# Vector-engine row statistics and root seed: waits on dve_c moved from the producing instruction to the consuming stage, and the stage counts re-derived

A Trainium2 kernel in raw Bass, reviewed for correctness before it was run.

## The reference

~~~python
import numpy as np
import jax
import jax.numpy as jnp
def _softmax(x, axis=-1):
    return jax.nn.softmax(x, axis=axis)
def _gelu(x):
    return jax.nn.gelu(x, approximate=True)
def _silu(x):
    return jax.nn.silu(x)
def _sigmoid(x):
    return jax.nn.sigmoid(x)
def _layernorm(x, axis=-1, eps=1e-05):
    m = jnp.mean(x, axis=axis, keepdims=True)
    v = jnp.var(x, axis=axis, keepdims=True)
    return (x - m) / jnp.sqrt(v + eps)
def _scatter_add(tgt, idx, src, axis=0):
    return tgt.at[idx].add(src)
def _segment_sum(src, seg, n):
    return jax.ops.segment_sum(src, seg, n)
kernel_name = 'mk_adj_preln_d1_adj_r2_fe6a57'
def setup_inputs(seed: int=0):
    np.random.seed(seed)
    _w = jnp.asarray
    def _rec_inputs():
        import jax
        import jax.numpy as jnp
        _gk = jax.random.key(seed)
        x = -1.003e-05 + 0.01 * jax.random.normal(jax.random.fold_in(_gk, 1), (8192, 128), jnp.float32)
        _w = (1.0 + jnp.arange(8192, dtype=jnp.float32)) ** (-0.5)
        _w = _w / _w.mean()
        _pij = jnp.clip(0.00195312 * _w[:, None] * _w[None, :], 0.0, 1.0)
        _a = jax.random.uniform(jax.random.fold_in(_gk, 2), (8192, 8192)) < _pij
        adj = _a.astype(jnp.int32)
        return (x, adj)
    x, adj = _rec_inputs()
    def _L0_gnn_setup():
        import jax, jax.numpy as jnp
        import numpy as np
        EPS = 1e-07
        MAX_NORM = 1.0 - 0.001
        ALPHA = 0.2
        NEG_INF = -9000000000000000.0
        def _proj(x, max_norm=MAX_NORM):
            norm = jnp.clip(jnp.linalg.norm(x, axis=-1, keepdims=True), EPS)
            return jnp.where(norm > max_norm, x / norm * max_norm, x)
        def _logmap0(x):
            norm = jnp.clip(jnp.linalg.norm(x, axis=-1, keepdims=True), EPS, 1.0 - EPS)
            return jnp.arctanh(norm) * x / norm
        def _expmap0(v):
            norm = jnp.clip(jnp.linalg.norm(v, axis=-1, keepdims=True), EPS)
            return jnp.tanh(norm) * v / norm
        key = jax.random.key(seed)
        k1, k2, k3 = jax.random.split(key, 3)
        N, D = (6144, 128)
        x = jax.random.normal(k1, (N, D), dtype=jnp.float32) * 0.01
        adj = jax.random.randint(k2, (N, N), 0, 2, dtype=jnp.int32)
        a = jax.random.normal(k3, (2 * D, 1), dtype=jnp.float32) * 0.2
        a = _proj(a, 0.9)
        return {'x': x, 'adj': adj, 'a': a}
    _L0_gnn_all = _L0_gnn_setup()
    _L0_gnn_in = {k: v for k, v in _L0_gnn_all.items() if k in ('a',)}
    del _L0_gnn_all
    return {'x': x, 'adj': adj, 'L0_gnn_a': _L0_gnn_in['a']}
def reference(x, adj, L0_gnn_a):
    import jax
    import jax.numpy as jnp
    def _L0_gnn_ref(x, adj, a):
        import jax, jax.numpy as jnp
        import numpy as np
        EPS = 1e-07
        MAX_NORM = 1.0 - 0.001
        ALPHA = 0.2
        NEG_INF = -9000000000000000.0
        def _proj(x, max_norm=MAX_NORM):
            norm = jnp.clip(jnp.linalg.norm(x, axis=-1, keepdims=True), EPS)
            return jnp.where(norm > max_norm, x / norm * max_norm, x)
        def _logmap0(x):
            norm = jnp.clip(jnp.linalg.norm(x, axis=-1, keepdims=True), EPS, 1.0 - EPS)
            return jnp.arctanh(norm) * x / norm
        def _expmap0(v):
            norm = jnp.clip(jnp.linalg.norm(v, axis=-1, keepdims=True), EPS)
            return jnp.tanh(norm) * v / norm
        D = a.shape[0] // 2
        x_tan = _logmap0(x)
        wh1 = x_tan @ a[:D]
        wh2 = x_tan @ a[D:]
        e = jax.nn.leaky_relu(wh1 + wh2.T, ALPHA)
        scores = jnp.where(adj > 0, e, NEG_INF)
        attention = jax.nn.softmax(scores, axis=1)
        x_tan_prime = attention @ x_tan
        return _proj(_expmap0(x_tan_prime))
    h = jnp.maximum(_layernorm(x, axis=-1), 0.0)
    x = x + _L0_gnn_ref(h, adj, L0_gnn_a)
    return x
_drawn_inputs = setup_inputs
def setup_inputs(seed=0):
    import zlib
    import numpy as np
    out = dict(_drawn_inputs(seed))
    spreads = {}
    factors = {}
    for name, (base, spread) in spreads.items():
        noise = np.random.default_rng([zlib.crc32(name.encode()), seed]).standard_normal(out[name].shape)
        drawn = base * np.exp(spread * noise) if base else spread * noise
        out[name] = jnp.asarray(drawn.astype(out[name].dtype))
    for name, factor in factors.items():
        out[name] = (out[name] * factor).astype(out[name].dtype)
    return out
~~~

## The kernel before

This version passed the check below.

~~~python
from contextlib import ExitStack
import concourse.bass as bass
from concourse import mybir
from concourse.bass import ds
ALU = mybir.AluOpType
ACT = mybir.ActivationFunctionType
AX_X = mybir.AxisListType.X
F32 = mybir.dt.float32
BF16 = mybir.dt.bfloat16
I32 = mybir.dt.int32
RMAX = bass.bass_isa.ReduceOp.max
P = 128
def gat_kernel(nc: bass.Bass, x: bass.AP, adj: bass.AP, att: bass.AP, out: bass.AP,
               a8_dram: bass.AP, brow_dram: bass.AP):
    N, D = x.shape
    NT = N // P
    R = 4
    BLK = R * P
    NB = N // BLK
    QW = 2048
    NQ = N // QW
    SQ = QW // P
    ST = N // P
    ORDER = [NQ - 1] + list(range(NQ - 1))
    DV = D + 1
    SLOPE = 0.2
    UP = 1.0 - SLOPE
    LN_EPS = 1e-5
    EPS = 1e-7
    NMAX = 1.0 - 2.0 ** -23
    MAX_NORM = 1.0 - 0.001
    BSC = 2.0 ** -24
    MARGIN = 60.0
    CH = 8
    NCH = NT // CH
    VA = 3
    VD = NT - VA * R * (NQ - 1)
    LEAD = 4
    LAG = 1
    SIGN_AT = [62, 2, 5, 9, 13, 17, 20, 24, 28, 32, 36, 40, 44, 47, 50, 54]
    MAX_AT = [1] + [j + 3 for j in SIGN_AT[1:]]
    STATS_AT = 58
    SAVE_AT, SQUARE_AT, TANH_AT = 6, 16, 40
    DEN_AT, SEED_AT, NORM_AT, GAIN_AT = 9, 22, 34, 46
    CONSTANTS = (0.5, 1.5)
    C_HALF, C_3HALF = range(2)
    ROOT_MAGIC = 0x5F3759DF
    TINY = 1e-30
    assert NB * BLK == N and D == P and ST % 4 == 0 and len(SIGN_AT) == NQ * R and NB % 2 == 0
    with ExitStack() as ctx:
        def sb(name, shape, dt=F32):
            return ctx.enter_context(nc.sbuf_tensor(name, shape, dt))
        def psum(name, shape, dt=F32):
            return ctx.enter_context(nc.psum_tensor(name, shape, dt))
        def sem(name):
            return ctx.enter_context(nc.semaphore(name))
        adj_sb = sb("adj_sb", [P, R, QW], I32)
        s_sb = sb("s_sb", [P, (NQ + 1) * R * QW], BF16)
        v = sb("v", [P, NT, DV])
        brow = sb("brow", [P, N], BF16)
        junk = sb("junk", [P, QW], BF16)
        a8row = sb("a8row", [P, 2 * BLK])
        t_sb = sb("t_sb", [P, 4, BLK])
        p_sb = sb("p_sb", [P, 4, BLK])
        diag = sb("diag", [P, 2 * BLK], BF16)
        fdiag = sb("fdiag", [P, BLK])
        musum = sb("musum", [P, DV])
        ident = sb("ident", [P, P])
        identb = sb("identb", [P, P], BF16)
        ones = sb("ones", [P, P])
        half = sb("half", [P, 2])
        avec = sb("avec", [P, 2])
        bns = sb("bns", [P, NT, 6])
        st = sb("st", [P, 16, NT])
        a8 = sb("a8", [P, NT])
        nb8 = sb("nb8", [P, NT])
        bias = sb("bias", [P, NT])
        mx = sb("mx", [P, 4])
        mxg = sb("mxg", [P, 4])
        glob = sb("glob", [P, 6])
        tr_a = sb("tr_a", [NT, P])
        tr_b = sb("tr_b", [NT, P], BF16)
        pm = sb("pm", [P, R, NQ])
        rs = sb("rs", [P, 6, R])
        acc_sb = sb("acc_sb", [P, R, DV])
        xb = sb("xb", [P, R, D])
        ob = sb("ob", [P, R, D])
        vb = sb("vb", [P, R, D])
        fs = sb("fs", [P, 12, R])
        sq = sb("sq", [P, R, D])
        con = sb("con", [P, 2, R])
        aoff = st[:, 5, :]
        u_t = s_sb[:, 0:2 * N].bitcast(F32)
        junk_p = p_sb[:, 0:2, :].rearrange("p k c -> p (k c)").bitcast(BF16)
        bnu = ob.rearrange("p r d -> p (r d)")[:, 0:6 * NT].rearrange("p (t k) -> p t k", k=6)
        mb = [psum(f"mb{i}", [P, 512]) for i in range(4)]
        acc = psum("acc", [P, 4 * 512])
        ab_ps = acc[:, 0:2 * NT].rearrange("p (t k) -> p t k", k=2)
        mu_ps = acc[:, 512:512 + DV]
        tr_ps = acc[:, 1024:1024 + 2 * P]
        x_in = [sem(f"x_in{i}") for i in range(NCH)]
        a_in = sem("a_in")
        adj_in = [sem(f"adj_in{r}") for r in range(R)]
        consts = sem("consts")
        v_ones = sem("v_ones")
        mean_ok = sem("mean_ok")
        stats_ok = sem("stats_ok")
        sqrt_ok = sem("sqrt_ok")
        relu_act = sem("relu_act")
        relu_dve = sem("relu_dve")
        norm_ok = sem("norm_ok")
        ut_ps = sem("ut_ps")
        ut_sb = sem("ut_sb")
        ab_ok = sem("ab_ok")
        log_in = sem("log_in")
        log_ok = sem("log_ok")
        fac_ok = sem("fac_ok")
        v_dve = sem("v_dve")
        v_act = sem("v_act")
        mu_ok = sem("mu_ok")
        mx_ok = sem("mx_ok")
        mxg_ok = sem("mxg_ok")
        rows_in = sem("rows_in")
        rows_ps = sem("rows_ps")
        rows_sb = sem("rows_sb")
        rows_out = sem("rows_out")
        brow_in = [sem(f"brow_in{q}") for q in range(NQ)]
        a8_in = sem("a8_in")
        dve_c = sem("dve_c")
        pool_c = sem("pool_c")
        signs = sem("signs")
        rowmax = sem("rowmax")
        diag_ok = sem("diag_ok")
        fdiag_ok = sem("fdiag_ok")
        flag_used = sem("flag_used")
        d_ok = sem("d_ok")
        masked = sem("masked")
        t_ok = sem("t_ok")
        exp_ok = sem("exp_ok")
        pv_ok = sem("pv_ok")
        acc_out = sem("acc_out")
        rden_ok = sem("rden_ok")
        vb_ok = sem("vb_ok")
        ss_ok = sem("ss_ok")
        seed_ok = sem("seed_ok")
        root_ok = sem("root_ok")
        inv_ok = sem("inv_ok")
        gain_ok = sem("gain_ok")
        tanh_in = sem("tanh_in")
        tanh_ok = sem("tanh_ok")
        xb_in = sem("xb_in")
        ob_ok = sem("ob_ok")
        out_ok = sem("out_ok")
        x_view = x.rearrange("(t p) d -> p t d", p=P)
        block = ctx.enter_context(nc.Block())
        def signs_of(q, r, parity):
            c = (q + (parity if q == NQ - 1 else 0)) * (R * QW) + r * QW
            return s_sb[:, c:c + QW]
        def vd(t):
            return v[:, t, 0:D]
        @block.sync
        def _(sp):
            for c in range(NCH):
                sp.dma_start(v[:, c * CH:(c + 1) * CH, 0:D],
                             x_view[:, c * CH:(c + 1) * CH, :]).then_inc(x_in[c], 16)
                if c == 0:
                    for k in range(2):
                        sp.dma_start(avec[:, k:k + 1], att[k * P:(k + 1) * P, :]).then_inc(a_in, 16)
            def load_item(b, k, r, wait):
                if wait is not None:
                    sp.wait_ge(signs, wait)
                q = (k + NQ - 1) % NQ
                sp.dma_start(adj_sb[:, r, :], adj[ds(b * BLK + r * P, P), ds(q * QW, QW)]
                             ).then_inc(adj_in[r], 16)
            for r in range(R):
                load_item(0, 0, r, None)
            for r in range(R):
                load_item(0, 1, r, r + 1)
            sp.wait_ge(rows_sb, 2)
            sp.dma_start(brow_dram.rearrange("(t p) -> t p", p=P), tr_b[:, :]).then_inc(rows_out, 16)
            sp.wait_ge(rows_out, 16)
            def load_brow(q):
                sp.dma_start(brow[:, q * QW:(q + 1) * QW],
                             brow_dram[q * QW:(q + 1) * QW].partition_broadcast(P)).then_inc(brow_in[q], 16)
            load_brow(ORDER[0])
            sp.dma_start(a8_dram.rearrange("(t p) -> t p", p=P), tr_a[:, :]).then_inc(rows_out, 16)
            load_brow(ORDER[1])
            for k in range(2, NQ):
                load_brow(ORDER[k])
                for r in range(R):
                    load_item(0, k, r, R * k + r - R + 1)
            sp.wait_ge(rows_out, 32)
            sp.dma_start(a8row[:, 0:BLK], a8_dram[0:BLK].partition_broadcast(P)).then_inc(a8_in, 16)
            def items(b):
                with sp.Fori(0, NQ) as k:
                    for r in range(R):
                        load_item(b, k, r, k * R + b * (R * NQ) + (r - R + 1))
                if not (isinstance(b, int) and b == 1):
                    sp.wait_ge(t_ok, (b - 1) * ST)
                sp.dma_start(a8row[:, ds(b % 2 * BLK, BLK)],
                             a8_dram[ds(b * BLK, BLK)].partition_broadcast(P)).then_inc(a8_in, 16)
            def rows(t, b):
                return t[ds(b * BLK, BLK), :].rearrange("(r p) d -> p r d", p=P)
            def load_x(b):
                sp.dma_start(xb[:, :, :], rows(x, b)).then_inc(xb_in, 16)
            def store(b):
                sp.wait_ge(ob_ok, b + 1)
                sp.dma_start(rows(out, b), ob[:, :, :]).then_inc(out_ok, 16)
            items(1)
            load_x(0)
            items(2)
            with sp.Fori(3, NB) as b:
                store(b - 3)
                load_x(b - 2)
                items(b)
            for b in range(NB - 3, NB):
                store(b)
                if b + 1 < NB:
                    load_x(b + 1)
            sp.wait_ge(out_ok, 16 * NB)
        @block.gpsimd
        def _(pool):
            nc.gpsimd.memset(ident[:, :], 0.0).then_inc(pool_c, 1)
            nc.gpsimd.memset(ones[:, :], 1.0).then_inc(vb_ok, 1)
            nc.gpsimd.memset(half[:, 0:1], 0.5)
            nc.gpsimd.memset(half[:, 1:2], -0.5)
            pool.wait_ge(pool_c, 1)
            nc.gpsimd.affine_select(out=ident[:, :], in_=ident[:, :], compare_op=ALU.not_equal, fill=1.0,
                                    base=0, pattern=[[-1, P]], channel_multiplier=1).then_inc(pool_c, 1)
            pool.wait_ge(pool_c, 2)
            nc.gpsimd.tensor_copy(identb[:, :], ident[:, :]).then_inc(consts, 1)
            nc.gpsimd.memset(v[:, :, D:DV], 1.0).then_inc(v_ones, 1)
            for c, value in enumerate(CONSTANTS):
                last = nc.gpsimd.memset(con[:, c, :], value)
            last.then_inc(pool_c, 1)
            pool.wait_ge(mx_ok, 1)
            nc.gpsimd.partition_all_reduce(mxg[:, 0:3], mx[:, 0:3], P, RMAX).then_inc(mxg_ok, 1)
            pool.wait_ge(pool_c, 3)
            G = nc.gpsimd
            dyn = {"base": 3}
            def chain(ins, n):
                ins.then_inc(pool_c, 1)
                pool.wait_ge(pool_c, dyn["base"] + n)
            def over_rows(small):
                return small.unsqueeze(2).broadcast_to([P, R, D])
            def over_tiles(square):
                return square.unsqueeze(1).broadcast_to([P, R, P])
            def diagonals(b, nth):
                pool.wait_ge(d_ok, nth)
                if not (isinstance(nth, int) and nth == 1):
                    pool.wait_ge(flag_used, b)
                half_of = diag[:, ds(b % 2 * BLK, BLK)].rearrange("p (r c) -> p r c", c=P)
                G.tensor_tensor(half_of, over_tiles(identb[:, :]), over_rows(rs[:, 4, :]), ALU.mult
                                ).then_inc(diag_ok, 1)
                G.tensor_tensor(fdiag[:, :].rearrange("p (r c) -> p r c", c=P), over_tiles(ident[:, :]),
                                over_rows(rs[:, 3, :]), ALU.mult).then_inc(fdiag_ok, 1)
            def weighted(done):
                pool.wait_ge(rden_ok, done)
                G.tensor_tensor(vb[:, :, :], acc_sb[:, :, 0:D], over_rows(fs[:, 0, :]), ALU.mult
                                ).then_inc(vb_ok, 1)
            def root(done):
                y, w = fs[:, 4, :], fs[:, 3, :]
                pool.wait_ge(seed_ok, done)
                chain(G.tensor_tensor(fs[:, 1, :], fs[:, 2, :], con[:, C_HALF, :], ALU.mult), 1)
                for k in range(3):
                    chain(G.tensor_tensor(w, y, y, ALU.mult), 4 * k + 2)
                    chain(G.tensor_tensor(w, w, fs[:, 1, :], ALU.mult), 4 * k + 3)
                    chain(G.tensor_tensor(w, con[:, C_3HALF, :], w, ALU.subtract), 4 * k + 4)
                    chain(G.tensor_tensor(y, y, w, ALU.mult), 4 * k + 5)
                G.tensor_tensor(fs[:, 5, :], fs[:, 2, :], y, ALU.mult).then_inc(root_ok, 1)
            ROOT_L, FIN_L = 13, 1
            def finish(done, n0):
                pool.wait_ge(gain_ok, done)
                if not (isinstance(done, int) and done == 1):
                    pool.wait_ge(out_ok, 16 * (done - 1))
                chain(G.tensor_tensor(ob[:, :, :], vb[:, :, :], over_rows(fs[:, 10, :]), ALU.mult), n0 + 1)
                pool.wait_ge(xb_in, 16 * done)
                G.tensor_tensor(ob[:, :, :], ob[:, :, :], xb[:, :, :], ALU.add).then_inc(ob_ok, 1)
            def output(done):
                weighted(done)
                root(done)
                finish(done, ROOT_L)
            diagonals(0, 1)
            diagonals(1, 2)
            output(1)
            diagonals(2, 3)
            base, per = 3 + ROOT_L + FIN_L, ROOT_L + FIN_L
            with pool.Fori(2, NB - 1) as done:
                dyn["base"] = (done - 2) * per + base
                output(done)
                diagonals(done + 1, done + 2)
            for done in (NB - 1, NB):
                dyn["base"] = 3 + (done - 1) * per
                output(done)
        @block.scalar
        def _(act):
            def sign(b, k, r, parity):
                q = ORDER[k]
                act.wait_ge(adj_in[r], b * (16 * NQ) + 16 * (k + 1))
                if not isinstance(b, int) or b > 1 or (b == 1 and k > 0):
                    act.wait_ge(masked, (b - 1) * ST + SQ * k)
                if not (isinstance(b, int) and b == 0) and r == 0 and k <= 1:
                    act.wait_ge(rowmax, b * (R * NQ))
                nc.scalar.activation(signs_of(q, r, parity), adj_sb[:, r, :], ACT.Sign, bias=half[:, 1:2]
                                     ).then_inc(signs, 1)
            def exp_step(b, j):
                act.wait_ge(t_ok, b * ST + (j + 1))
                if j >= 4 or not (isinstance(b, int) and b == 0):
                    act.wait_ge(pv_ok, b * ST + (j - 3))
                nc.scalar.activation(p_sb[:, j % 4, :], t_sb[:, j % 4, :], ACT.Exp, bias=bias[:, j:j + 1]
                                     ).then_inc(exp_ok, 1)
            def save_acc(b):
                act.wait_ge(pv_ok, b * ST + ST)
                act.wait_ge(vb_ok, b + 1)
                a = acc[:, ds(b % 2 * 1024, 1024)].rearrange("p (k w) -> p k w", w=512)[:, :, 0:2 * DV]
                for k in range(2):
                    nc.scalar.activation(acc_sb[:, 2 * k:2 * k + 2, :], a[:, k, :].rearrange(
                        "p (r d) -> p r d", d=DV), ACT.Copy).then_inc(acc_out, 1)
            def squares(done):
                act.wait_ge(vb_ok, done + 1)
                for r in range(R):
                    nc.scalar.activation(sq[:, r, :], vb[:, r, :], ACT.Square, accum_out=fs[:, 11, r:r + 1]
                                         ).then_inc(ss_ok, 1)
            def tanh(done):
                act.wait_ge(tanh_in, done)
                nc.scalar.activation(fs[:, 7, :], fs[:, 6, :], ACT.Tanh).then_inc(tanh_ok, 1)
            def act_block(b, parity, items, ahead, finish):
                for j in range(ST):
                    if items and j in SIGN_AT[1:]:
                        n = SIGN_AT.index(j)
                        sign(b + 1, n // R, n % R, 1 - parity)
                    if ahead and j == SIGN_AT[0]:
                        sign(b + 2, 0, 0, parity)
                    if finish and j == SAVE_AT:
                        save_acc(b - 1)
                    if finish and j == SQUARE_AT:
                        squares(b)
                    if finish and j == TANH_AT:
                        tanh(b)
                    exp_step(b, j)
            act.wait_ge(consts, 1)
            nc.scalar.activation(glob[:, 5:6], half[:, 0:1], ACT.Sqrt).then_inc(sqrt_ok, 1)
            for c in range(NCH + 1):
                for t in range(c * CH, min((c + 1) * CH, NT)):
                    if t == c * CH:
                        act.wait_ge(mean_ok, c + 1)
                    if t % 4 != 3:
                        nc.scalar.activation(vd(t), vd(t), ACT.Relu, bias=st[:, 6, t:t + 1]).then_inc(relu_act, 1)
                if c == NCH - 1:
                    act.wait_ge(stats_ok, 1)
                    nc.scalar.activation(st[:, 4, :], st[:, 3, :], ACT.Sqrt).then_inc(sqrt_ok, 1)
                for g in range(max(c - 1, 0) * CH // 4, c * CH // 4):
                    act.wait_ge(ut_ps, g + 1)
                    nc.scalar.activation(u_t[:, g * 512:(g + 1) * 512], mb[g % 4][:, :], ACT.Copy
                                         ).then_inc(ut_sb, 1)
                    if g == NT // 4 - 4:
                        act.wait_ge(norm_ok, 1)
                        nc.scalar.activation(st[:, 8, :], st[:, 7, :], ACT.Sqrt).then_inc(sqrt_ok, 1)
                    if g == NT // 4 - 3:
                        act.wait_ge(log_in, 1)
                        nc.scalar.activation(st[:, 11, :], st[:, 10, :], ACT.Ln).then_inc(log_ok, 1)
                    if g >= NT // 4 - R:
                        sign(0, 0, g - (NT // 4 - R), 0)
            act.wait_ge(rows_ps, 1)
            nc.scalar.activation(tr_b[:, :], tr_ps[0:NT, P:2 * P], ACT.Copy).then_inc(rows_sb, 1)
            nc.scalar.activation(tr_a[:, :], tr_ps[0:NT, 0:P], ACT.Copy).then_inc(rows_sb, 1)
            act.wait_ge(ab_ok, 1)
            for k in range(1, NQ):
                for r in range(R):
                    sign(0, k, r, 0)
                    for t in range(VD + VA * (R * k + r - R), VD + VA * (R * k + r - R + 1)):
                        nc.scalar.activation(vd(t), vd(t), ACT.Copy, scale=st[:, 13, t:t + 1]).then_inc(v_act, 1)
            sign(1, 0, 0, 1)
            act_block(0, 0, True, True, False)
            with act.Fori(0, NB // 2 - 2) as pair:
                b = pair * 2 + 1
                act_block(b, 1, True, True, True)
                act_block(b + 1, 0, True, True, True)
            act_block(NB - 3, 1, True, True, True)
            act_block(NB - 2, 0, True, False, True)
            act_block(NB - 1, 1, False, False, True)
            save_acc(NB - 1)
            squares(NB)
            tanh(NB)
        @block.vector
        def _(dve):
            links = [0]
            def link(ins):
                links[0] += 1
                ins.then_inc(dve_c, 1)
                dve.wait_ge(dve_c, links[0])
            V = nc.vector
            for c in range(NCH + 1):
                cs = slice(c * CH, (c + 1) * CH)
                if c < NCH:
                    dve.wait_ge(x_in[c], 16)
                    for t in range(c * CH, (c + 1) * CH):
                        last = V.bn_stats(bns[:, t, :], vd(t))
                    link(last)
                    link(V.tensor_tensor(st[:, 0, cs], bns[:, cs, 1], bns[:, cs, 4], ALU.add))
                    V.tensor_scalar(st[:, 6, cs], st[:, 0, cs], -0.5, None, ALU.mult).then_inc(mean_ok, 1)
                    dve.wait_ge(mean_ok, c + 1)
                    for t in range(c * CH + 3, (c + 1) * CH, 4):
                        V.tensor_scalar(vd(t), vd(t), st[:, 6, t:t + 1], 0.0, ALU.add, ALU.max
                                        ).then_inc(relu_dve, 1)
                else:
                    link(V.tensor_tensor(st[:, 1, :], bns[:, :, 1], bns[:, :, 4], ALU.subtract))
                    link(V.tensor_tensor(st[:, 2, :], bns[:, :, 2], bns[:, :, 5], ALU.add))
                    link(V.tensor_tensor(st[:, 1, :], st[:, 1, :], st[:, 1, :], ALU.mult))
                    link(V.tensor_scalar(st[:, 2, :], st[:, 2, :], 1.0 / D, LN_EPS, ALU.mult, ALU.add))
                    V.scalar_tensor_tensor(st[:, 3, :], st[:, 1, :], 0.25, st[:, 2, :], ALU.mult, ALU.add
                                           ).then_inc(stats_ok, 1)
                if c > 0:
                    for t in range((c - 1) * CH, c * CH):
                        if t % 4 == 0:
                            dve.wait_ge(relu_act, (t // 4 + 1) * 3)
                            dve.wait_ge(relu_dve, t // 4 + 1)
                        last = V.bn_stats(bnu[:, t, :], vd(t))
            link(last)
            link(V.tensor_tensor(st[:, 0, :], bnu[:, :, 1], bnu[:, :, 1], ALU.mult))
            link(V.tensor_tensor(st[:, 1, :], bnu[:, :, 4], bnu[:, :, 4], ALU.mult))
            link(V.tensor_tensor(st[:, 2, :], bnu[:, :, 2], bnu[:, :, 5], ALU.add))
            link(V.tensor_tensor(st[:, 0, :], st[:, 0, :], st[:, 1, :], ALU.add))
            V.scalar_tensor_tensor(st[:, 7, :], st[:, 0, :], D / 2.0, st[:, 2, :], ALU.mult, ALU.add
                                   ).then_inc(norm_ok, 1)
            dve.wait_ge(sqrt_ok, 2)
            link(V.reciprocal(st[:, 5, :], st[:, 4, :]))
            dve.wait_ge(sqrt_ok, 3)
            link(V.tensor_tensor(st[:, 8, :], st[:, 8, :], st[:, 5, :], ALU.mult))
            link(V.tensor_scalar(st[:, 8, :], st[:, 8, :], EPS, NMAX, ALU.max, ALU.min))
            link(V.tensor_scalar(st[:, 9, :], st[:, 8, :], -1.0, 1.0, ALU.mult, ALU.add))
            link(V.reciprocal(st[:, 9, :], st[:, 9, :]))
            V.scalar_tensor_tensor(st[:, 10, :], st[:, 8, :], 1.0, st[:, 9, :], ALU.add, ALU.mult
                                   ).then_inc(log_in, 1)
            link(V.tensor_tensor(st[:, 12, :], st[:, 8, :], st[:, 8, :], ALU.mult))
            link(V.tensor_scalar(st[:, 13, :], st[:, 12, :], 1.0 / 13, 1.0 / 11, ALU.mult, ALU.add))
            for k in (9, 7, 5, 3, 1):
                link(V.tensor_tensor(st[:, 13, :], st[:, 13, :], st[:, 12, :], ALU.mult))
                link(V.tensor_scalar(st[:, 13, :], st[:, 13, :], 1.0 / k, None, ALU.add))
            link(V.reciprocal(st[:, 9, :], st[:, 8, :]))
            dve.wait_ge(log_ok, 1)
            link(V.scalar_tensor_tensor(st[:, 14, :], st[:, 11, :], 0.5, st[:, 9, :], ALU.mult, ALU.mult))
            link(V.tensor_scalar(st[:, 15, :], st[:, 8, :], 0.2, None, ALU.is_lt))
            link(V.tensor_tensor(st[:, 13, :], st[:, 13, :], st[:, 14, :], ALU.subtract))
            link(V.tensor_tensor(st[:, 13, :], st[:, 13, :], st[:, 15, :], ALU.mult))
            link(V.tensor_tensor(st[:, 13, :], st[:, 13, :], st[:, 14, :], ALU.add))
            link(V.tensor_tensor(st[:, 13, :], st[:, 13, :], st[:, 5, :], ALU.mult))
            dve.wait_ge(ab_ok, 1)
            V.scalar_tensor_tensor(a8[:, :], ab_ps[:, :, 0], UP, st[:, 13, :], ALU.mult, ALU.mult)
            link(V.tensor_tensor(st[:, 1, :], ab_ps[:, :, 1], st[:, 13, :], ALU.mult))
            link(V.tensor_scalar(st[:, 2, :], st[:, 1, :], -1.0, None, ALU.mult))
            V.tensor_reduce(mx[:, 0:1], a8[:, :], AX_X, ALU.max)
            V.tensor_reduce(mx[:, 1:2], st[:, 1, :], AX_X, ALU.max)
            V.tensor_reduce(mx[:, 2:3], st[:, 2, :], AX_X, ALU.max).then_inc(mx_ok, 1)
            V.tensor_scalar(nb8[:, :], st[:, 1, :], -UP, None, ALU.mult)
            dve.wait_ge(mxg_ok, 1)
            link(V.tensor_scalar(glob[:, 1:2], mxg[:, 2:3], -1.0, -1.0, ALU.mult, ALU.add))
            V.tensor_scalar(st[:, 3, :], st[:, 1, :], glob[:, 1:2], BSC, ALU.subtract, ALU.mult
                            ).then_inc(rows_in, 1)
            link(V.tensor_tensor(glob[:, 5:6], mxg[:, 0:1], mxg[:, 1:2], ALU.add))
            link(V.scalar_tensor_tensor(glob[:, 3:4], mxg[:, 1:2], SLOPE, glob[:, 5:6], ALU.mult, ALU.max))
            link(V.tensor_scalar(glob[:, 0:1], glob[:, 3:4], MARGIN, None, ALU.add))
            link(V.tensor_tensor(glob[:, 4:5], glob[:, 0:1], glob[:, 1:2], ALU.subtract))
            V.tensor_scalar(aoff, a8[:, :], -1.0, glob[:, 4:5], ALU.mult, ALU.add)
            V.scalar_tensor_tensor(glob[:, 2:3], glob[:, 1:2], -SLOPE, glob[:, 0:1], ALU.mult, ALU.add)
            V.tensor_scalar(bias[:, :], st[:, 1, :], glob[:, 0:1], None, ALU.subtract)
            for t in range(VD):
                last = V.tensor_scalar(vd(t), vd(t), st[:, 13, t:t + 1], None, ALU.mult)
            last.then_inc(v_dve, 1)
            def row_max(k, r, parity, product=junk[:, :]):
                q = ORDER[k]
                V.tensor_tensor_reduce(product, signs_of(q, r, parity), brow[:, q * QW:(q + 1) * QW], 1.0,
                                       -1.0, ALU.mult, ALU.max, pm[:, r, q:q + 1]).then_inc(rowmax, 1)
            dyn = {"base": None}
            def chain(ins, n):
                ins.then_inc(dve_c, 1)
                dve.wait_ge(dve_c, dyn["base"] + n)
            STATS_L, SEED_L = 2, 1
            def row_stats(b, nth, stage, n0):
                if stage == 0:
                    dve.wait_ge(rowmax, nth * (R * NQ))
                    if not (isinstance(nth, int) and nth == 1):
                        dve.wait_ge(fdiag_ok, b)
                    chain(V.tensor_reduce(rs[:, 0, :], pm[:, :, :], AX_X, ALU.max), n0 + 1)
                if stage == 1:
                    V.scalar_tensor_tensor(rs[:, 1, :], rs[:, 0, :], -1.0 / BSC, aoff[:, ds(b * R, R)],
                                           ALU.mult, ALU.add)
                    V.tensor_scalar(rs[:, 3, :], rs[:, 0, :], 0.0, None, ALU.is_le)
                    chain(V.tensor_scalar(rs[:, 2, :], rs[:, 0, :], -SLOPE / BSC, glob[:, 2:3],
                                          ALU.mult, ALU.add), n0 + 2)
                if stage == 2:
                    V.tensor_tensor(rs[:, 4, :], rs[:, 1, :], rs[:, 2, :], ALU.min).then_inc(d_ok, 1)
            def step(b, j):
                dve.wait_ge(masked, b * ST + (j + 1))
                if j >= 4 or not (isinstance(b, int) and b == 0):
                    dve.wait_ge(exp_ok, b * ST + (j - 3))
                V.scalar_tensor_tensor(t_sb[:, j % 4, :], a8row[:, ds(b % 2 * BLK, BLK)], nb8[:, j:j + 1],
                                       mb[j % 4][:, :], ALU.max, ALU.add).then_inc(t_ok, 1)
            def fin_den(done):
                dve.wait_ge(acc_out, done * 2 + 4)
                V.reciprocal(fs[:, 0, :], acc_sb[:, :, D]).then_inc(rden_ok, 1)
            def fin_seed(done, n0):
                dve.wait_ge(ss_ok, done * R)
                chain(V.tensor_scalar(fs[:, 2, :], fs[:, 11, :], TINY, None, ALU.max), n0 + 1)
                V.tensor_scalar(fs[:, 4, :].bitcast(I32), fs[:, 2, :].bitcast(I32), -0.5, float(ROOT_MAGIC),
                                ALU.mult, ALU.add).then_inc(seed_ok, 1)
            def fin_norm(done):
                dve.wait_ge(root_ok, done)
                V.tensor_scalar(fs[:, 6, :], fs[:, 5, :], EPS, None, ALU.max).then_inc(tanh_in, 1)
                V.tensor_scalar(fs[:, 8, :], fs[:, 4, :], 1.0 / EPS, None, ALU.min).then_inc(inv_ok, 1)
            def fin_gain(done):
                dve.wait_ge(tanh_ok, done)
                dve.wait_ge(inv_ok, done)
                V.scalar_tensor_tensor(fs[:, 10, :], fs[:, 7, :], MAX_NORM, fs[:, 8, :], ALU.min, ALU.mult
                                       ).then_inc(gain_ok, 1)
            def dve_block(b, parity, items, finish):
                n = 0
                for j in range(ST):
                    if j == 0:
                        dve.wait_ge(a8_in, b * 16 + 16)
                    if items and j in MAX_AT:
                        k = MAX_AT.index(j)
                        dve.wait_ge(signs, (b + 1) * (R * NQ) + (k + 1))
                        dve.wait_ge(rowmax, (b + 1) * (R * NQ) + k)
                    step(b, j)
                    if items and j in MAX_AT:
                        row_max(k // R, k % R, 1 - parity)
                    if finish and j == DEN_AT:
                        fin_den(b)
                    if finish and j == SEED_AT:
                        fin_seed(b, n)
                        n += SEED_L
                    if finish and j == NORM_AT:
                        fin_norm(b)
                    if finish and j == GAIN_AT:
                        fin_gain(b)
                    if items and STATS_AT <= j < STATS_AT + 3:
                        row_stats(b + 1, b + 2, j - STATS_AT, n)
                if items:
                    n += STATS_L
                return n
            for k in range(NQ):
                dve.wait_ge(brow_in[ORDER[k]], 16)
                for r in range(R):
                    dve.wait_ge(signs, R * k + r + 1)
                    if R * k + r >= 2:
                        dve.wait_ge(rowmax, R * k + r - 1)
                    row_max(k, r, 0, (junk[:, :], junk_p)[r % 2])
            dyn["base"] = links[0]
            for stage in range(3):
                row_stats(0, 1, stage, 0)
            dve.wait_ge(mu_ok, 1)
            V.tensor_copy(musum[:, :], mu_ps).then_inc(acc_out, 4)
            dyn["base"] = links[0] + STATS_L
            n = dve_block(0, 0, True, False)
            base, per = dyn["base"] + n, STATS_L + SEED_L
            with dve.Fori(0, NB // 2 - 1) as pair:
                b = pair * 2 + 1
                dyn["base"] = (b - 1) * per + base
                assert dve_block(b, 1, True, True) == per
                dyn["base"] = (b - 1) * per + (base + per)
                dve_block(b + 1, 0, True, True)
            dyn["base"] = (NB - 2) * per + base
            n = dve_block(NB - 1, 1, False, True)
            fin_den(NB)
            fin_seed(NB, n)
            fin_norm(NB)
            fin_gain(NB)
        @block.tensor
        def _(pe):
            T = nc.tensor
            pe.wait_ge(consts, 1)
            pe.wait_ge(a_in, 32)
            for g in range(NT // 4 + 2):
                if g < NT // 4:
                    pe.wait_ge(relu_act, 3 * g + 3)
                    pe.wait_ge(relu_dve, g + 1)
                    if g >= 4:
                        pe.wait_ge(ut_sb, g - 3)
                    for k in range(4):
                        last = T.transpose(mb[g % 4][:, k * P:(k + 1) * P], vd(4 * g + k), ident[:, :])
                    last.then_inc(ut_ps, 1)
                if g >= 2:
                    pe.wait_ge(ut_sb, g - 1)
                    for t in range(4 * (g - 2), 4 * (g - 1)):
                        last = T.matmul(ab_ps[:, t, :], u_t[:, t * P:(t + 1) * P], avec[:, :],
                                        start=True, stop=True)
            last.then_inc(ab_ok, 1)
            pe.wait_ge(rows_in, 1)
            T.transpose(tr_ps[0:NT, 0:P], a8[:, :], ident[:, :])
            T.transpose(tr_ps[0:NT, P:2 * P], st[:, 3, :], ident[:, :]).then_inc(rows_ps, 1)
            pe.wait_ge(v_dve, 1)
            pe.wait_ge(v_ones, 1)
            for t in range(NT):
                if t >= VD:
                    pe.wait_ge(v_act, t - VD + 1)
                last = T.matmul(mu_ps, ones[:, :], v[:, t, :], start=(t == 0), stop=(t == NT - 1))
            last.then_inc(mu_ok, 1)
            def transpose_step(j, parity, free):
                if free is not None:
                    pe.wait_ge(t_ok, free)
                for r in range(R):
                    last = T.matmul(mb[j % 4][:, r * P:(r + 1) * P],
                                    signs_of(j // SQ, r, parity)[:, j % SQ * P:(j % SQ + 1) * P],
                                    diag[:, parity * BLK + r * P:parity * BLK + (r + 1) * P],
                                    start=True, stop=True)
                last.then_inc(masked, 1)
            def sums_of(r, parity):
                c = parity * 1024 + (r // 2) * 512 + (r % 2) * DV
                return acc[:, c:c + DV]
            def product_step(b, j, parity):
                pe.wait_ge(exp_ok, b * ST + (j + 1))
                for r in range(R):
                    last = T.matmul(sums_of(r, parity), p_sb[:, j % 4, r * P:(r + 1) * P], v[:, j, :],
                                    start=False, stop=True, skip_group_check=True)
                last.then_inc(pv_ok, 1)
            def open_block(b, parity):
                pe.wait_ge(fdiag_ok, b + 1)
                pe.wait_ge(acc_out, b * 2 + 2)
                for r in range(R):
                    last = T.matmul(sums_of(r, parity), fdiag[:, r * P:(r + 1) * P], musum[:, :],
                                    start=(r % 2 == 0), stop=True, skip_group_check=True)
                last.then_inc(flag_used, 1)
            def pe_block(b, parity, first=False, last_block=False):
                open_block(b, parity)
                for j in range(ST):
                    if j + LEAD < ST:
                        transpose_step(j + LEAD, parity, b * ST + (j + 1))
                    elif not last_block:
                        if j + LEAD == ST:
                            pe.wait_ge(diag_ok, b + 2)
                        transpose_step(j + LEAD - ST, 1 - parity, b * ST + (j + 1))
                    if j >= LAG:
                        product_step(b, j - LAG, parity)
                    elif not first:
                        product_step(b - 1, j - LAG + ST, 1 - parity)
            pe.wait_ge(acc_out, 4)
            pe.wait_ge(diag_ok, 1)
            for j in range(LEAD):
                transpose_step(j, 0, None)
            pe_block(0, 0, first=True)
            with pe.Fori(0, NB // 2 - 1) as pair:
                pe_block(pair * 2 + 1, 1)
                pe_block(pair * 2 + 2, 0)
            pe_block(NB - 1, 1, last_block=True)
            for j in range(ST - LAG, ST):
                product_step(NB - 1, j, 1)
def kernel(x, adj, L0_gnn_a):
    import numpy as _np
    import concourse.bacc as _bacc
    from concourse import mybir as _mybir
    from concourse.bass_utils import run_bass_kernel_spmd as _run
    nc = _bacc.Bacc("TRN2", target_bir_lowering=False, num_devices=1)
    arrays, args = {}, []
    for name, value in (("x", x), ("adj", adj), ("att", L0_gnn_a)):
        a = _np.ascontiguousarray(value)
        arrays[f"in_{name}_dram"] = a
        args.append(nc.dram_tensor(f"in_{name}_dram", a.shape, _mybir.dt.from_np(a.dtype), kind="ExternalInput").ap())
    n, d = arrays["in_x_dram"].shape
    args.append(nc.dram_tensor("out_0_dram", (n, d), _mybir.dt.float32, kind="ExternalOutput").ap())
    args.append(nc.dram_tensor("a8_rows_dram", (n,), _mybir.dt.float32, kind="Internal").ap())
    args.append(nc.dram_tensor("b_rows_dram", (n,), _mybir.dt.bfloat16, kind="Internal").ap())
    gat_kernel(nc, *args)
    r = _run(nc, [arrays], core_ids=[0])
    return r.results[0]["out_0_dram"]
~~~

## The change

The Vector stream used to wait on its own `dve_c` straight after each statistics or seed instruction that increments it, so it sat idle until that result had landed. The change splits the work into stages placed at consecutive steps j. Each stage waits for the previous one only when its result is needed, so a full `step` runs in between. `fin_seed` becomes two stages at `SEED_AT` and `SEED_AT + 1`, and `row_stats` keeps its three stages with the waits moved into stages 1 and 2. The offsets into `dve_c` are fixed per block so that the loop totals stay as they were.

~~~diff
--- before.py
+++ after.py
@@ -471,25 +471,24 @@
                 q = ORDER[k]
                 V.tensor_tensor_reduce(product, signs_of(q, r, parity), brow[:, q * QW:(q + 1) * QW], 1.0,
                                        -1.0, ALU.mult, ALU.max, pm[:, r, q:q + 1]).then_inc(rowmax, 1)
             dyn = {"base": None}
-            def chain(ins, n):
-                ins.then_inc(dve_c, 1)
-                dve.wait_ge(dve_c, dyn["base"] + n)
             STATS_L, SEED_L = 2, 1
             def row_stats(b, nth, stage, n0):
                 if stage == 0:
                     dve.wait_ge(rowmax, nth * (R * NQ))
                     if not (isinstance(nth, int) and nth == 1):
                         dve.wait_ge(fdiag_ok, b)
-                    chain(V.tensor_reduce(rs[:, 0, :], pm[:, :, :], AX_X, ALU.max), n0 + 1)
+                    V.tensor_reduce(rs[:, 0, :], pm[:, :, :], AX_X, ALU.max).then_inc(dve_c, 1)
                 if stage == 1:
+                    dve.wait_ge(dve_c, dyn["base"] + (n0 + 1))
                     V.scalar_tensor_tensor(rs[:, 1, :], rs[:, 0, :], -1.0 / BSC, aoff[:, ds(b * R, R)],
                                            ALU.mult, ALU.add)
                     V.tensor_scalar(rs[:, 3, :], rs[:, 0, :], 0.0, None, ALU.is_le)
-                    chain(V.tensor_scalar(rs[:, 2, :], rs[:, 0, :], -SLOPE / BSC, glob[:, 2:3],
-                                          ALU.mult, ALU.add), n0 + 2)
+                    V.tensor_scalar(rs[:, 2, :], rs[:, 0, :], -SLOPE / BSC, glob[:, 2:3],
+                                    ALU.mult, ALU.add).then_inc(dve_c, 1)
                 if stage == 2:
+                    dve.wait_ge(dve_c, dyn["base"] + (n0 + 2))
                     V.tensor_tensor(rs[:, 4, :], rs[:, 1, :], rs[:, 2, :], ALU.min).then_inc(d_ok, 1)
             def step(b, j):
                 dve.wait_ge(masked, b * ST + (j + 1))
                 if j >= 4 or not (isinstance(b, int) and b == 0):
@@ -498,13 +497,16 @@
                                        mb[j % 4][:, :], ALU.max, ALU.add).then_inc(t_ok, 1)
             def fin_den(done):
                 dve.wait_ge(acc_out, done * 2 + 4)
                 V.reciprocal(fs[:, 0, :], acc_sb[:, :, D]).then_inc(rden_ok, 1)
-            def fin_seed(done, n0):
-                dve.wait_ge(ss_ok, done * R)
-                chain(V.tensor_scalar(fs[:, 2, :], fs[:, 11, :], TINY, None, ALU.max), n0 + 1)
-                V.tensor_scalar(fs[:, 4, :].bitcast(I32), fs[:, 2, :].bitcast(I32), -0.5, float(ROOT_MAGIC),
-                                ALU.mult, ALU.add).then_inc(seed_ok, 1)
+            def fin_seed(done, stage, n0):
+                if stage == 0:
+                    dve.wait_ge(ss_ok, done * R)
+                    V.tensor_scalar(fs[:, 2, :], fs[:, 11, :], TINY, None, ALU.max).then_inc(dve_c, 1)
+                if stage == 1:
+                    dve.wait_ge(dve_c, dyn["base"] + (n0 + 1))
+                    V.tensor_scalar(fs[:, 4, :].bitcast(I32), fs[:, 2, :].bitcast(I32), -0.5,
+                                    float(ROOT_MAGIC), ALU.mult, ALU.add).then_inc(seed_ok, 1)
             def fin_norm(done):
                 dve.wait_ge(root_ok, done)
                 V.tensor_scalar(fs[:, 6, :], fs[:, 5, :], EPS, None, ALU.max).then_inc(tanh_in, 1)
                 V.tensor_scalar(fs[:, 8, :], fs[:, 4, :], 1.0 / EPS, None, ALU.min).then_inc(inv_ok, 1)
@@ -513,9 +515,9 @@
                 dve.wait_ge(inv_ok, done)
                 V.scalar_tensor_tensor(fs[:, 10, :], fs[:, 7, :], MAX_NORM, fs[:, 8, :], ALU.min, ALU.mult
                                        ).then_inc(gain_ok, 1)
             def dve_block(b, parity, items, finish):
-                n = 0
+                n = SEED_L if finish else 0
                 for j in range(ST):
                     if j == 0:
                         dve.wait_ge(a8_in, b * 16 + 16)
                     if items and j in MAX_AT:
@@ -526,11 +528,10 @@
                     if items and j in MAX_AT:
                         row_max(k // R, k % R, 1 - parity)
                     if finish and j == DEN_AT:
                         fin_den(b)
-                    if finish and j == SEED_AT:
-                        fin_seed(b, n)
-                        n += SEED_L
+                    if finish and j in (SEED_AT, SEED_AT + 1):
+                        fin_seed(b, j - SEED_AT, 0)
                     if finish and j == NORM_AT:
                         fin_norm(b)
                     if finish and j == GAIN_AT:
                         fin_gain(b)
@@ -562,9 +563,10 @@
                 dve_block(b + 1, 0, True, True)
             dyn["base"] = (NB - 2) * per + base
             n = dve_block(NB - 1, 1, False, True)
             fin_den(NB)
-            fin_seed(NB, n)
+            for stage in range(2):
+                fin_seed(NB, stage, n)
             fin_norm(NB)
             fin_gain(NB)
         @block.tensor
         def _(pe):
~~~

## The check

The check is the build for the chip, then a run in the instruction-level simulator with its race detector on. The run must end, and the outputs must be finite and agree with the reference within bounds. The ways it can end:

A. it passes
B. a data race: two accesses to the same memory (SBUF, PSUM or DRAM) that nothing orders, a PSUM bank conflict among them
C. a semaphore race: a wait that different increments can meet, or an increment or clear that is not ordered with a wait and can change what the wait sees
D. deadlock or hang: instructions wait on each other for ever, whether the build finds the cycle, the simulator stops, or the run times out
E. NaN or inf turns up in an output or on the way
F. wrong values: finite, but they differ from the reference by more than the check allows
G. a read of memory that was never written or still holds another tile's data, or an access out of bounds
H. the build refuses the kernel: no space, an operand or instruction that the hardware rules do not allow, or a check of the builder such as low-precision accumulation
I. the chip stops the program with an error

## The review, before the run

**Counts on `dve_c`.** Only Vector instructions increment it and only the Vector stream waits on it. Let L be `links[0]` after setup.
- The first `row_stats(0, 1, stage, 0)` runs with base L. It increments to L+1 and L+2, and waits for L+1 in stage 1 and L+2 in stage 2.
- `dve_block(0, 0, True, False)` has base L+2. `n = SEED_L if finish else 0` gives 0, the waits are L+3 and L+4, and the block returns 2. So `base` = L+4 and `per` = 3.
- In the loop, b runs from 1 to 14 with base B = (b-1)*3 + L+4. `fin_seed(b, j - SEED_AT, 0)` increments to B+1 at j=22 and waits for B+1 at j=23. `row_stats` gets n = 1, so it increments to B+2 at j=58, waits for it at 59, increments to B+3 at 59 and waits for it at 60. The block returns 1+2 = 3, so the assert holds.
- The last block, b=15, has base (16-2)*3 + L+4. `fin_seed` takes it to +1 and the block returns n = 1. The tail `fin_seed(NB, stage, n)` increments to +2 and waits for +2.

No second `dve_c` increment is issued before the previous one has been waited for. Each wait therefore has one increment that can meet it.

**Read after write on the same engine.** The Trainium skill's Vector engine page says that back-to-back Vector instructions do not make such a read safe without a semaphore, so the review looks for each removed wait before its reader.
- `rs[:, 0, :]` is read only in stage 1, behind `dyn["base"] + (n0 + 1)`.
- `rs[:, 1, :]` and `rs[:, 2, :]` are read in stage 2, behind `n0 + 2`. The increment sits on the last of the three stage 1 instructions, as before.
- `fs[:, 2, :]` is read in stage 1 of `fin_seed` behind its wait, and by GpSimd only after `seed_ok`, which stage 1 raises.

**Accesses the old wait fenced by accident.** Between j=58 and 60 only `step` runs, since the last entry of `MAX_AT` is 57. It touches `t_sb`, `a8row`, `nb8` and `mb`, none of them used by the statistics. `pm` is read by the reduce at j=58 and next written by `row_max` at j=1 of the next block, after the wait at j=59. At j=23 a `row_max` sits between the two seed stages, but it writes only `junk` and `pm`. Setup writes to `aoff` and `glob[:, 2:3]` are still followed by the `rowmax` waits and the stage 1 wait.

**Reuse across blocks.** `rs[:, 3, :]` and `rs[:, 4, :]` are overwritten only after `dve.wait_ge(fdiag_ok, b)`, which is unchanged. `fs[:, 2, :]` and `fs[:, 4, :]` are rewritten after `fin_norm` has waited on `root_ok`, so GpSimd has finished with them. ACT cannot rewrite `fs[:, 11, :]` until the next `vb_ok`, which depends on a later `rden_ok` from Vector.

**Deadlock.** `seed_ok` now comes after step 23 and its `row_max`.
- Step 23 needs `masked` up to b*64+24 and `exp_ok` up to b*64+20. The `row_max` needs the sign issued by ACT at j=20. None of these depends on `seed_ok`.
- ACT blocks on `tanh_in` only at j=40, and Vector blocks on `root_ok` only at j=34.
- `d_ok` is still raised at j=60. PE needs the resulting `diag_ok` only for the next block's transposes, while Vector's steps to 63 use transposes issued by PE's j=59. No cycle closes.

**Build.** The Vector `chain` is removed and has no remaining caller; GpSimd keeps its own. Both `fin_seed` call sites match the new signature, and `SEED_AT + 1` = 23 lies inside the loop.

**Numerics, shapes and PSUM.** Operands, operations and matmul flags are unchanged, so values cannot move.

The place that deserves the least trust is the bookkeeping of `n` in `dve_block`, where the seed uses a literal 0 while `row_stats` and the tail use n. The numbers above close it for all three kinds of block.

Chances: A 95%, B 2%, C 0.5%, D 1%, E 0.2%, F 0.5%, G 0.2%, H 0.5%, I 0.1%.

Forecast: A

## The result

The version passed the check.

## Which parts matter

Each of these was run through the same check:

- the change without its part at lines 475 to 477 (from `def chain(ins, n):`) of the kernel before: passed the check

## Why

Every wait taken off a producer comes back in front of that result's first reader, on the same count. `links[0]` after setup is called L here.

**Where timing really changed.** Before the first block the three stages run back to back in `for stage in range(3)`. The wait that opens stage 1 therefore directly follows the reduce, as it did in the old `chain`. The tail's `for stage in range(2)` is the same case. Only the calls inside `dve_block` now have other work between producer and wait.

**Seed, j=22 and 23.** Stage 0 writes `fs[:, 2, :]` and raises `dve_c`. Stage 1 opens with `dve.wait_ge(dve_c, dyn["base"] + (n0 + 1))` and then reads it. At j=23 the loop runs `step`, then a `row_max` (23 is in `MAX_AT`; the last block, without items, has none), then stage 1. Neither of the first two touches `fs` or `dve_c`. GpSimd still reads `fs[:, 2, :]` only after `seed_ok`, which stage 1 raises.

**Row statistics, j=58 to 60.** The last entry of `MAX_AT` is 57, so only `step` comes between the stages. `rs[:, 0, :]` is read behind the `n0 + 1` wait. `rs[:, 1, :]` and `rs[:, 2, :]` are read behind the `n0 + 2` wait. `pm` is next written at j=1 of the following block, long after the reduce was waited for.

**Numbers.**
- The first block starts from L+2, waits for L+3 and L+4, and returns 2.
- With base B, every finishing block except the last uses B+1 for the seed and B+2 and B+3 for the statistics. It returns 3, which is `per`.
- The last block, b=15, uses B+1, and the tail uses B+2.
- Each increment is waited for before the next one is issued, so no wait can be met by the wrong instruction.

**Slips that would have broken it (none run).**
- If `n` had still started at 0 in a finishing block, stage 1 of `row_stats` would wait for B+1. The seed has already reached that value at j=22, so `rs[:, 0, :]` would be read with no order after the reduce. The block would also return 2, and the `assert` on the odd block would stop the build.
- If the tail passed 0 instead of `n`, it would wait for a value already reached and read `fs[:, 2, :]` unordered.
- If the in-loop seed had passed 1, the wait at j=23 would ask for B+2. The reduce that raises it stands at j=58, later in the same stream, so Vector would wait for itself.

**Later `seed_ok`.** Vector waits on `root_ok` at j=34 and ACT waits on `tanh_in` at j=40. Both stand after j=23 in code order. Nothing that step 23 or its `row_max` waits for depends on the `seed_ok` raised in the same block; what depends on earlier blocks' `seed_ok` has been raised by then.

**What the runs settle.** The full change passed. It also passed with the Vector `chain` left defined; no Vector code calls it any more, so that run shows only that deleting the helper does nothing. No run puts a wait back, removes a wait or shifts a count. The account of the waits and counts therefore rests on the code and on the one pass. Whether the change saves time is not shown.

## On a chip

The Trainium skill's Vector engine page reports stale same-engine reads on trn2 without a semaphore, and here the code keeps a wait before each such read of `rs` and `fs[:, 2, :]`. The wait for `rs[:, 1, :]` hangs on the increment of the last of the three stage 1 instructions, so it relies on Vector instructions finishing in order, as the version before did. No run on a chip is shown, and neither is any gain in time.

## The review in hindsight

The forecast was right. The step that decided it was the walk through `dve_c` for the first block, the loop blocks and the tail, ending in "No second `dve_c` increment is issued before the previous one has been waited for." Listing what runs between the separated stages closed the other risk, the fences lost by accident.

One argument left a step unsaid. The review says `rs[:, 3, :]` and `rs[:, 4, :]` are overwritten only after the `fdiag_ok` wait. That semaphore is raised by the GpSimd instruction that reads `rs[:, 3, :]`; the reader of `rs[:, 4, :]` raises `diag_ok`. An order for `rs[:, 4, :]` that does not lean on GpSimd finishing its two instructions in turn comes through `diag_ok`, the transposes behind it and the `masked` wait in `step`. The conclusion stands, and the change does not touch that path.

## What to carry to other kernels

When a wait moves from behind its producer to in front of its consumer, list every instruction that now runs between the two and check what it reads, writes and increments. Recount the semaphore for each kind of trip: first, loop body, last and tail. An offset too low is met early and leaves a read unordered, while one too high can make a stream wait for its own later instruction. The Trainium skill's Vector engine page gives the reason the wait must survive, or an explicit drain replace it, where producer and reader stay back to back, as in the setup and the tail here: program order alone does not make a same-engine read after write safe.
